# A change to a kernel

A Trainium2 kernel in Tile. Each change is traced through the code before it is run; then its result is given, and at the end why.

## The inputs

The reference program's inputs, by name, type and shape:

~~~text
L0_attn_x: float32 [16, 256, 256]
L0_attn_wq: float32 [256, 256]
L0_attn_wk: float32 [64, 256]
L0_attn_wv: float32 [64, 256]
L0_attn_wo: float32 [256, 256]
L0_ffn_Wr: float32 [8, 256]
L0_ffn_Wg: float32 [8, 256, 128]
L0_ffn_Wu: float32 [8, 256, 128]
L0_ffn_Wd: float32 [8, 128, 256]
L0_ffn_Wg_s: float32 [256, 128]
L0_ffn_Wu_s: float32 [256, 128]
L0_ffn_Wd_s: float32 [128, 256]
L1_attn_qkv_w: float32 [3072, 256]
L1_attn_g_w: float32 [2048, 256]
L1_attn_b_w: float32 [16, 256]
L1_attn_gk_w: float32 [16, 256]
L1_attn_conv_w: float32 [3072, 4]
L1_attn_out_norm_w: float32 [128]
L1_attn_o_w: float32 [256, 2048]
L1_ffn_lut: float32 [16]
L1_ffn_gate_idx: int32 [688, 256]
L1_ffn_up_idx: int32 [688, 256]
L1_ffn_down_idx: int32 [256, 688]
~~~

## The kernel

This version passes the check below. Parts that the changes do not touch are left out, as marked.

~~~python
from contextlib import ExitStack
from itertools import cycle
import numpy as np
import concourse.bass as bass
import concourse.tile as tile
from concourse import mybir
from concourse._compat import with_exitstack
F32 = mybir.dt.float32
I32 = mybir.dt.int32
U8 = mybir.dt.uint8
F16 = mybir.dt.float16
BF16 = mybir.dt.bfloat16
# ... lines 13 to 15 left out
AX = mybir.AxisListType
PSUM = bass.MemoryType.PSUM
DRAM = bass.MemoryType.DRAM
P = 128
B, S, D = 16, 256, 256
NT = B * S // P
NSB = NT // 4
# ... lines 23 to 25 left out
NE, INTER0 = 8, 128
H1, KV1, DK = 16, 4, 128
G = H1 // KV1
LEVELS = (2, 4, 8, 16, 32)
XS = 2.0**12
WS, NS, OS, HS = 2.0**13, 2.0**10, 20.0, 0.5
PS0_BUFS = {"s": 3, "m": 3, "e": 1, "y": 1}
PS0_ROLE = {"s": "s", "t": "s", "p": "m", "n": "e", "v": "m", "o": "m", "r": "s", "e": "e", "y": "y", "l": "m", "g": "m"}
PS_BUFS = {"pr": 2, "fr": 3, "bk": 3}
# ... lines 35 to 37 left out
def bcast(ap, axis, n):
    shape = list(ap.shape)
    shape.insert(axis, n)
    return ap.unsqueeze(axis).to_broadcast(shape)
def weave(*parts):
    turns = sorted((lo + (hi - lo) * (k + 0.5) / n, at, g) for at, (g, n, lo, hi) in enumerate((*x, 0, 1)[:4] if len(x) == 2 else x for x in parts) if g is not None for k in range(n))
    for _, _, g in turns:
        next(g, None)
@with_exitstack
def kernel_body(ctx: ExitStack, tc: tile.TileContext, a, out):
    nc = tc.nc
    PE, ACT, DVE, POOL = nc.tensor, nc.scalar, nc.vector, nc.gpsimd
    persist = ctx.enter_context(tc.tile_pool(name="persist", bufs=1))
    dram = ctx.enter_context(tc.tile_pool(name="scratch", bufs=1, space=DRAM))
    psum = None
    ident = persist.tile([P, P], F32, tag="ident", name="ident")
    nc.sync.dma_start(out=ident, in_=a["ident"])
# ... lines 55 to 59 left out
        )
    load_x(slice(0, 2))
    neghalf = persist.tile([P, 16], F32, tag="neghalf", name="neghalf")
    POOL.memset(neghalf, -0.5)
    def rsqrt_(t, n):
        POOL.tensor_tensor(t, t, neghalf[:, :n], ALU.pow)
    identh = persist.tile([P, P], F16, tag="identh", name="identh")
    DVE.tensor_copy(identh, ident)
    def normed(pool, name, tiles, xn, scale):
# ... lines 69 to 75 stand in the diff
        DVE.tensor_scalar(rs, mv[:, :n, 1], EPS, None, ALU.add)
# ... lines 77 to 84 stand in the diff
    def three(ps, l, r):
        todo = [(c, m, n) for c in range(2) for m, n in ((0, 0), (0, 1), (1, 0))]
        for k, (c, m, n) in enumerate(todo):
            PE.matmul(ps, lhsT=l[m][:, c], rhs=r[n][:, c], start=k == 0, stop=k == len(todo) - 1)
    def normed_pair(pool, tiles, tag, bufs, bank, dt=F32R, scale=1):
        n, nm = len(tiles), f"{tag}_{tiles[0]}"
        xn = pool.tile([P, n, D], F32, tag="ln_xn", name=f"xn_{nm}", bufs=1)
        normed(pool, nm, tiles, [xn[:, i] for i in range(n)], scale)
        pair = [pool.tile([P, 2, n * P], dt, tag=f"{tag}{m}", name=f"{tag}{m}_{nm}", bufs=bufs) for m in range(2)]
        cs = 4 // n
        for c0 in range(0, 2, cs):
            pt = bank(f"xnp_{nm}_{c0}").rearrange("p (c t) -> p c t", c=cs)
            for c in range(cs):
                for i in range(n):
                    PE.transpose(pt[:, c, i * P : (i + 1) * P], xn[:, i, (c0 + c) * P : (c0 + c + 1) * P], ident)
            halve([t[:, c0 : c0 + cs] for t in pair], pt)
        return pair
    ones = persist.tile([P, P], F32, tag="ones", name="ones")
    POOL.memset(ones, 1.0)
    def greatest_of(p, bank, ts, name, sizes=()):
        n = len(ts)
        m = p.tile([P, n], F32, tag="mx", name=f"mx_{name}", bufs=2)
        for k, parts in enumerate(ts):
            mk = p.tile([P, len(parts)], F32, tag=f"mk{k}", name=f"mk_{name}_{k}", bufs=2)
            for l, t in enumerate(parts):
                t = t("max")
                DVE.tensor_reduce(mk[:, l : l + 1], t, AX.XY if len(t.shape) == 3 else AX.X, ALU.max, apply_absolute_value=True)
                yield
            DVE.tensor_reduce(m[:, k : k + 1], mk, AX.X, ALU.max)
# ... lines 114 to 116 left out
        PE.transpose(pm[:n, :P], m, ident)
        mt = p.tile([n, 1], F32, tag="mt", name=f"mt_{name}", bufs=2)
        DVE.tensor_reduce(mt, pm[:n, :P], AX.X, ALU.max)
        diag = p.tile([n, n], F32, tag="diag", name=f"diag_{name}", bufs=2)
        DVE.tensor_scalar(diag, ident[:n, :n], mt[:, 0:1], None, ALU.mult)
        pb = bank(f"pb_{name}")
        PE.matmul(pb[:, :n], lhsT=ones[:n, :], rhs=diag, start=True, stop=True)
# ... lines 124 to 126 left out
    def scales(p, most, name, bufs=2):
        n = most.shape[-1]
        up, down = (p.tile([P, n], F32, tag=f"{k}_{name[:2]}", name=f"{k}_{name}", bufs=bufs) for k in ("up", "down"))
        DVE.reciprocal(up, most)
        DVE.tensor_scalar(up, up, WS, None, ALU.mult)
        DVE.tensor_scalar(down, most, 1.0 / (WS * NS), None, ALU.mult)
        return up, down
    def split(pair, t, scale):
        ACT.activation(pair[0], t, AF.Copy, scale=scale)
        DVE.scalar_tensor_tensor(pair[1], t, scale, pair[0], ALU.mult, ALU.subtract)
# ... lines 137 to 140 left out
            except StopIteration as e:
                return e.value
    wl = {k: dram.tile([cols, rows], F32, tag=f"wl_{k}", name=f"wl_{k}") for k, rows, cols in LOOKED_UP}
    def lookups(pool, bank):
        R, L = P // NLUT, 688
        def small(n, shape, dt=F32):
            return pool.tile([P] + shape, dt, tag=f"lk_{n}", name=f"lk_{n}", bufs=1)
        lut, value, entry, rest = small("lut", [1]), small("value", [1]), small("entry", [R]), small("rest", [R])
# ... lines 149 to 160 stand in the diff
            flat[name] = dram.tile([P, 2 * L], BF16, tag=f"ix_{name}", name=f"ix_{name}")
            src = a[name].rearrange("(p m) -> p m", p=P)
            for at in range(0, 2 * L, L):
                ix = pool.tile([P, L], I32, tag="lk_w", name=f"ix_{name}_{at}", bufs=1)
                xb = pool.tile([P, L], BF16, tag="lk_o", name=f"xb_{name}_{at}")
                nc.sync.dma_start(out=ix, in_=src[:, at : at + L])
                POOL.tensor_copy(xb, ix)
                nc.sync.dma_start(out=flat[name][:, at : at + L], in_=xb)
                yield
        for name, rows, cols in LOOKED_UP:
            n = rows // R
            for c in range(0, cols, P):
                m = min(P, cols - c)
                src = flat[name].rearrange("p m -> (p m)")[c * rows : (c + m) * rows].rearrange("(r m) -> r m", r=R)
                w = pool.tile([P, L], F32, tag="lk_w", name=f"lk_w_{name}_{c}", bufs=1)[:m, :rows].rearrange("p (r n) -> p r n", r=R)
                step = L // m
                for k0 in range(0, n, step):
                    ks = min(step, n - k0)
                    xb = pool.tile([P, L], BF16, tag="lk_x", name=f"xr_{name}_{c}_{k0}")[:, : ks * m]
# ... lines 180 to 189 stand in the diff
    onw, onw_size, most_conv = (persist.tile([P, 1], F32, tag=n, name=n) for n in ("onw", "onw_size", "most_conv"))
    beta = persist.tile([P, NT, H1], F32, tag="beta", name="beta")
    xd = [[dram.tile([P, 2, 512], F16, tag=f"xd{s}_{n}", name=f"xd{s}_{n}") for n in range(2)] for s in range(NSB)]
    al_d, dc_d = (dram.tile([NT, H1, P], F32, tag=n, name=n) for n in ("al_d", "dc_d"))
    ws = {}
    halves = lambda k, cols=slice(None): [a[k][c * P : (c + 1) * P, cols] for c in range(2)]
    def weights(j, p, one, stage):
        home = persist if j % 2 == 0 else p
        tile = lambda name, shape, dt=F32: home.tile([P] + shape, dt, tag=name, name=f"{name}_{j}", bufs=1)
        sources = lambda name, srcs: [lambda use, n=n, src=src: stage(f"{name}_{use}_{n}", src) for n, src in enumerate(srcs)]
        wqkv = [tile(f"wqkv{n}", [2, (G + 2) * P], F16) for n in range(2)]
        blocks = [(slice(G * j * P, G * (j + 1) * P), slice(0, G * P))]
        blocks += [(slice(at * P, (at + 1) * P), slice(to * P, (to + 1) * P)) for at, to in ((H1 + j, G), (H1 + KV1 + j, G + 1))]
        parts = sources(f"q{j}", [t for cols, _ in blocks for t in halves("qkvT", cols)])
        most = yield from greatest_of(p, one, [parts], f"q_{j}")
        up, down = scales(home, most, f"q_{j}", 1)
        for n, part in enumerate(parts):
            split([w[:, n % 2, blocks[n // 2][1]] for w in wqkv], part("split"), up[:, 0:1])
            yield
        cv = tile("cv", [G + 2, 4])
        for n, (at, to, m) in enumerate(((G * j, 0, G), (H1 + j, G, 1), (H1 + KV1 + j, G + 1, 1))):
            DVE.tensor_scalar(cv[:, to : to + m, :], conv[:, at : at + m, :], down[:, 0:1], None, ALU.mult)
        sv = tile("sv", [2])
        DVE.tensor_tensor(sv[:, 0:1], most[:, 0:1], most_conv, ALU.mult)
        DVE.tensor_scalar(sv[:, 0:1], sv[:, 0:1], 1e-12, 1e12, ALU.max, ALU.min)
        DVE.reciprocal(sv[:, 0:1], sv[:, 0:1])
        DVE.tensor_tensor(sv[:, 1:2], sv[:, 0:1], sv[:, 0:1], ALU.mult)
        DVE.tensor_scalar(sv[:, 1:2], sv[:, 1:2], DK * EPS, None, ALU.mult)
        ws[j] = dict(wqkv=wqkv, cv=cv, sv=sv)
        wg = [tile(f"wga{n}", [2, G * P], F16) for n in range(2)]
        wo = [tile(f"woa{n}", [G, D], F16) for n in range(2)]
        parts = sources(f"g{j}", halves("gT", slice(G * j * P, G * (j + 1) * P)) + [a["oT"][(G * j + h) * P : (G * j + h + 1) * P, :] for h in range(G)])
        most = yield from greatest_of(p, one, [parts[:2], parts[2:]], f"g_{j}", [(1, onw_size)])
        up, down = scales(home, most, f"g_{j}", 1)
        out = tile("outs", [3])
        DVE.tensor_tensor(out[:, 2:3], up[:, 1:2], onw, ALU.mult)
        for n, part in enumerate(parts):
            if n < 2:
                split([w[:, n] for w in wg], part("split"), up[:, 0:1])
            else:
                split([w[:, n - 2] for w in wo], part("split"), out[:, 2:3])
            yield
        DVE.tensor_scalar(out[:, 0:1], up[:, 0:1], OS / WS, None, ALU.mult)
        DVE.scalar_tensor_tensor(out[:, 1:2], down[:, 1:2], NS / OS, most[:, 0:1], ALU.mult, ALU.mult)
        ws[j].update(wg=wg, wo=wo, gdown=down, out=out)
    def gates(p, one):
        nc.sync.dma_start(out=conv, in_=a["conv"].rearrange("(n p) k -> p n k", p=P))
        nc.sync.dma_start(out=onw, in_=a["onw"].unsqueeze(1))
        DVE.scalar_tensor_tensor(onw_size, onw, -1.0, onw, ALU.mult, ALU.max)
        st = p.tile([P, 2, 2 * H1], F32, tag="ga", name="st_bgk", bufs=1)
        nc.sync.dma_start(out=st, in_=a["bgkT"].rearrange("(c p) n -> p c n", p=P))
        most = yield from greatest_of(p, one, [[lambda use: st], [lambda use: conv]], "bg")
        up, down = scales(p, most, "bg", 1)
# ... lines 243 to 259 stand in the diff
            DVE.tensor_scalar(l, e, 1.0, None, ALU.add)
            DVE.tensor_scalar(bt, z[:, :, :H1], 0.0, None, ALU.is_ge)
            DVE.tensor_tensor(bt, bt, e[:, :, :H1], ALU.max)
            DVE.reciprocal(l[:, :, :H1], l[:, :, :H1])
# ... lines 264 to 280 stand in the diff
        wpool = l0.enter_context(tc.tile_pool(name="w0", bufs=1))
        p = l0.enter_context(tc.tile_pool(name="a", bufs=2))
        def bank(name, tag, dt=F32):
            return psum.tile([P, 512 if dt == F32 else 1024], dt, tag=PS0_ROLE[tag], name=name, bufs=PS0_BUFS[PS0_ROLE[tag]])
        def load(name, shape, src, queue=nc.scalar):
            t = wpool.tile(list(shape), F32, tag=name, name=f"w_{name}")
            queue.dma_start(out=t, in_=src)
            return t
        def load_pair(name, shape, srcs):
            pair = [wpool.tile([P] + list(shape), F32R, tag=f"{name}{m}", name=f"w_{name}{m}") for m in range(2)]
            for n, (at, src) in enumerate(srcs):
                hi, lo = (at(t) for t in pair)
                st = p.tile([P, 512], F32, tag="e32", name=f"st_{name}_{n}", bufs=3)
                st = st[:, : hi.shape[1] * hi.shape[2]].rearrange("p (c n) -> p c n", c=hi.shape[1])
                nc.sync.dma_start(out=st, in_=src)
                halve((hi, lo), st)
            return pair
# ... lines 298 to 300 left out
        cos_t, sin_t, cosk_t, sink_t = (load(k, [P, S], a[k], nc.sync) for k in ("cos", "sin", "cosk", "sink"))
        mb = []
        for n in ("cmask", "cmaskT"):
            st = p.tile([P, P], F32, tag="t1", name=f"st_{n}", bufs=1)
            nc.sync.dma_start(out=st, in_=a[n])
            mb.append(wpool.tile([P, P], BF16, tag=n, name=f"w_{n}"))
            DVE.tensor_copy(mb[-1], st)
        identb = wpool.tile([P, P], BF16, tag="identb", name="identb")
        DVE.tensor_copy(identb, ident)
        Qt, Kt, V, qd, kd = [], [], [], [], []
        zero, one_ = (p.tile([P, S], BF16, tag=n, name=n, bufs=1) for n in ("zero", "one"))
        POOL.memset(zero, 0.0)
        POOL.memset(one_, 1.0)
        for n in range(3):
            Qt.append(wpool.tile([P, 4, 4, 2, P], BF16, tag=f"Qt{n}", name=f"Qt{n}"))
            Kt.append(wpool.tile([P, 2, 4, S], BF16, tag=f"Kt{n}", name=f"Kt{n}"))
# ... lines 317 to 321 left out
            qd.append(dram.tile([51, 2, 16 * S], BF16, tag=f"qd{n}", name=f"qd{n}"))
            kd.append(dram.tile([6, 8, 2, 2, 4 * S], BF16, tag=f"kd{n}", name=f"kd{n}"))
            nc.sync.dma_start(out=qd[n][48:].rearrange("n f (h t) -> (n f h) t", t=S), in_=zero[:96])
        for n in range(4):
            V.append(wpool.tile([P, 2, KV0, 25], BF16, tag=f"V{n}", name=f"V{n}"))
            POOL.memset(V[n][:, :, :, 0:1], 1.0)
        def prepare(b):
            if b + 1 < B:
                load_x(slice(2 * b + 2, 2 * b + 4))
            xT = normed_pair(p, range(2 * b, 2 * b + 2), "xT1", 1, lambda n: bank(n, "p"))
# ... lines 332 to 353 left out
            parts = both.bitcast(BF16).rearrange("p (m n t) -> p m n t", m=3, n=3)
# ... lines 355 to 380 left out
        def greatest(b):
# ... lines 382 to 388 left out
            nm = p.tile([P, 2, 32], F32, tag="nm", name=f"nm_{b}")
            for g in range(KV0):
                g2, half = g // 2, g % 2
                at = 16 * half + 4 * g2
# ... lines 393 to 398 left out
                for r2 in (0, 2):
# ... lines 400 to 403 left out
                    DVE.tensor_reduce(nm[:, 1, at + r2 : at + r2 + 2], ps, AX.X, ALU.max, negate=True)
                    yield
            np_ = p.tile([P, 2, 3, 32], BF16, tag="np", name=f"np_{b}", bufs=1)
            rest = p.tile([P, 2, 32], F32, tag="nr", name=f"nr_{b}", bufs=1)
            DVE.tensor_copy(np_[:, :, 0], nm)
            DVE.tensor_tensor(rest, nm, np_[:, :, 0], ALU.subtract)
            DVE.tensor_copy(np_[:, :, 1], rest)
            DVE.tensor_tensor(np_[:, :, 2], rest, np_[:, :, 1], ALU.subtract)
# ... lines 412 to 414 left out
            nt = p.tile([96, S], BF16, tag="nt", name=f"nt_{b}", bufs=1)
            DVE.tensor_copy(nt, pt[:96, :S])
            nd = dram.tile([96, S], BF16, tag="nd", name=f"nd_{b}", bufs=2)
# ... lines 418 to 422 left out
        def attention(b):
            qt, kt, v = Qt[b % 3], Kt[b % 3], V[b % 4]
            on = p.tile([P, 2, D], F32, tag="on", name=f"on_{b}", bufs=1)
            def weights(g):
                g2, half = g // 2, g % 2
                eh, el = [], []
                for n, (k, i) in enumerate(((0, 0), (0, 1), (1, 1))):
                    ps = bank(f"t_{b}_{g}_{n}", "t").rearrange("p (r q) -> p r q", r=4)
                    PE.matmul(ps, lhsT=kt[:, half, g2, k * P : (k + 1) * P], rhs=qt[:, g2, :, i, :], start=True, stop=k != i)
                    if k == i:
                        PE.matmul(ps, lhsT=identb, rhs=bcast(mb[1], 1, 4), start=False, stop=True)
                    e32 = p.tile([P, 4, P], F32, tag="e32", name=f"e32_{b}_{g}_{n}", bufs=3)
                    ACT.activation(e32, ps, AF.Exp, scale=SC0)
                    for name, es in (("eh", eh), ("el", el)):
                        es.append(p.tile([P, 4, P], F16, tag=name, name=f"{name}_{b}_{g}_{n}", bufs=5))
                    ACT.activation(eh[n], ps, AF.Exp, scale=SC0)
# ... lines 439 to 463 stand in the diff
            pt = bank(f"oT_{b}", "o")
            for i in range(2):
                for c in range(2):
                    PE.transpose(pt[:, c * S + i * P : c * S + (i + 1) * P], on[:, i, c * P : (c + 1) * P], ident)
            halve([t.rearrange("p c t -> p (c t)") for t in oT], pt)
            yield
            py = bank(f"y_{b}", "o").rearrange("p (i n) -> p i n", i=2)
            for i in range(2):
                three(py[:, i, :], [t[:, :, i * P : (i + 1) * P] for t in oT], wo)
# ... lines 473 to 502 stand in the diff
            DVE.tensor_tensor(d, top[1], top[0], ALU.subtract)
            ACT.activation(d, d, AF.Exp, scale=experts_down[0][:, 3:4])
            DVE.tensor_scalar(w1, d, 1.0, None, ALU.add)
# ... lines 506 to 527 stand in the diff
            last = b == B - 1
            y = bank(f"ye_{b}", "v" if last else "y").rearrange("p (i n) -> p i n", i=2)
            order = [NE] + list(range(NE))
            def up(e):
                if e < NE:
                    cb = p.tile([P, S], F32, tag="cb", name=f"cb_{b}_{e}", bufs=2)
                    nc.sync.dma_start(out=cb, in_=bcast(comb[e], 0, P))
                pgu = bank(f"pgu_{b}_{e}", "s" if last else "e").rearrange("p (n t) -> p n t", n=2)
                for n, w in enumerate((wg, wu)):
                    three(pgu[:, n], [t[:, e] for t in w], xT)
                h = p.tile([P, S], F32, tag="h", name=f"h_{b}_{e}")
# ... lines 539 to 549 stand in the diff
                for i in range(2):
                    for k, (m, n) in enumerate(((0, 0), (0, 1), (1, 0))):
                        PE.matmul(
                            y[:, i], lhsT=pair[m][:, i * P : (i + 1) * P], rhs=wd[n][:, e, :],
                            start=e == order[0] and i == k == 0, stop=e == order[-1] and i == 1 and k == 2)
            h = yield from up(order[0])
            for n, e in enumerate(order):
                nxt = (yield from up(order[n + 1])) if n < NE else None
                down(e, h)
                h = nxt
                yield
            xs = x[:, 2 * b : 2 * b + 2, :]
            DVE.scalar_tensor_tensor(xs, y, y_down[:, 0:1], xs, ALU.mult, ALU.add)
            yield
        wo = load_pair("wo", [2, D], [(whole, cpn(a["woT"]))])
        iota8 = load("iota8", [P, NE], a["iota8"].unsqueeze(0).to_broadcast([P, NE]))
        def pieces(name, rearr):
            def bring(src):
                def stage(use):
                    t = p.tile([P, 512], F32, tag="e32", name=f"st_{name}_{use}_{src.offset}", bufs=3)
                    t = t[:, : src.shape[1] * src.shape[2]].rearrange("p (c n) -> p c n", c=src.shape[1])
                    nc.sync.dma_start(out=t, in_=src)
                    return t
                return stage
            return [bring(rearr(a[name][e : e + 2])) for e in range(0, NE, 2)] + [bring(rearr(a[f"{name}_s"].unsqueeze(0)))]
        srcs = [pieces(n, lambda t: t.rearrange("e (c p) n -> p (e c) n", p=P)) for n in ("wg", "wu")]
        srcs.append(pieces("wd", lambda t: t.rearrange("e p n -> p e n")))
        wr32 = load("wr32", [P, 2, NE], cpn(a["wrT"]), nc.sync)
        half_down, y_down = (wpool.tile([P, 1], F32, tag=n, name=n) for n in ("half_down", "y_down"))
        experts_down = []
        def pair_of(name, shape):
            return [wpool.tile([P] + shape, F16, tag=f"{name}{m}", name=f"w_{name}{m}") for m in range(2)]
        wg, wu, wd, wr = pair_of("wg", [NE + 1, 2, INTER0]), pair_of("wu", [NE + 1, 2, INTER0]), pair_of("wd", [NE + 1, D]), pair_of("wr", [2, NE])
        def expert_weights():
            most = yield from greatest_of(p, lambda n: bank(n, "r"), srcs + [[lambda use: wr32]], "experts")
            up_, down = scales(wpool, most, "experts", 1)
            experts_down.append(down)
            DVE.tensor_scalar(half_down, down[:, 0:1], 0.5, None, ALU.mult)
            DVE.tensor_tensor(y_down, most[:, 0:1], most[:, 1:2], ALU.mult)
            DVE.scalar_tensor_tensor(y_down, y_down, 1.0 / (HS * WS), most[:, 2:3], ALU.mult, ALU.mult)
            split(wr, wr32, up_[:, 3:4])
            for n in (NE // 2, *range(NE // 2)):
                for k, w in enumerate((wg, wu, wd)):
                    at = [t[:, 2 * n : min(2 * n + 2, NE + 1)] for t in w]
                    split(at if k == 2 else [t.rearrange("p e c n -> p (e c) n") for t in at], srcs[k][n]("split"), up_[:, k : k + 1])
                    yield
# ... lines 596 to 612 stand in the diff
        wpool = l3.enter_context(tc.tile_pool(name="w3", bufs=1))
        p = l3.enter_context(tc.tile_pool(name="c", bufs=2))
        NF, tags = len(FC), {"g": 2, "u": 2, "y": 2, "t": 2}
        def bank(name, tag):
            return psum.tile([P, 512], F32, tag=tag, name=name, bufs=tags[tag])
        def pairs(name, shape):
            return [wpool.tile([P] + shape, F32R, tag=f"{name}{m}", name=f"{name}{m}") for m in range(2)]
        wg1, wu1, wd1 = pairs("wg1", [2, NF * P]), pairs("wu1", [2, NF * P]), pairs("wd1", [NF, D])
        for pair, k in ((wg1, "gidx"), (wu1, "uidx")):
            for c in range(2):
# ... lines 623 to 625 left out
                halve([w[:, c] for w in pair], t)
        t = p.tile([P, NF, D], F32, tag="std", name="std", bufs=1)
        POOL.memset(t[:, NF - 1, :], 0.0)
        for n, (r0, rows) in enumerate(FC):
            nc.sync.dma_start(out=t[:rows, n, :], in_=wl["didx"][r0 : r0 + rows, :])
        halve(wd1, t)
        def up(s, xT, h):
            for n in range(NF):
                pg, pu = bank(f"fg_{s}_{n}", "g"), bank(f"fu_{s}_{n}", "u")
                for ps, w in ((pg, wg1), (pu, wu1)):
                    three(ps, [t[:, :, n * P : (n + 1) * P] for t in w], xT)
# ... lines 637 to 639 left out
                ACT.copy(h[0][:, n, :], sg)
                POOL.tensor_tensor(h[1][:, n, :], sg, h[0][:, n, :].bitcast(F32), ALU.subtract)
                yield
        def down(s, h):
            y = p.tile([P, 4, D], F32, tag="y", name=f"y_{s}")
            for i2 in range(2):
                py = bank(f"fy_{s}_{i2}", "y").rearrange("p (i n) -> p i n", i=2)
                for i in range(2):
                    at = slice((2 * i2 + i) * P, (2 * i2 + i + 1) * P)
                    todo = [(n, m, o) for n in range(NF) for m, o in ((0, 0), (0, 1), (1, 0))]
# ... lines 650 to 657 left out
        xT, last = ahead(0), None
        for s in range(NSB):
# ... lines 660 to 662 left out
            xT = ahead(s + 1) if s + 1 < NSB else None
            last = down(s, h)
        for _ in last:
# ... lines 666 to 670 left out
def gated_delta(tc, ctx, a, x, ident, identh, ones, psum, made, ws, weights, rsqrt_):
    nc = tc.nc
    PE, ACT, DVE, POOL = nc.tensor, nc.scalar, nc.vector, nc.gpsimd
    xd, al_d, dc_d, beta = made
    wp = ctx.enter_context(tc.tile_pool(name="w2", bufs=1))
    p = ctx.enter_context(tc.tile_pool(name="b", bufs=2))
    def bank(name, tag, dt=F32):
        return psum.tile([P, 512 if dt == F32 else 1024], dt, tag=tag, name=name, bufs=PS_BUFS[tag])
    one = lambda name: bank(name, "pr")
    def const(name, shape=(P, P), dt=F32):
# ... lines 681 to 698 left out
    def three(ps, w, wcols, xs, xcols, flip=False):
        todo = [(c, m, n) for c in range(2) for m, n in ((0, 0), (0, 1), (1, 0))]
        for k, (c, m, n) in enumerate(todo):
            l, r = w[m][:, c, wcols], xs[n][:, c, xcols]
            PE.matmul(ps, lhsT=r if flip else l, rhs=l if flip else r, start=k == 0, stop=k == len(todo) - 1)
    def project(s, j, xT, w, r):
        nm = f"{s}_{j}"
        eq = p.tile([P, 4, G], F32, tag="eq", name=f"eq_{nm}", bufs=3)
# ... lines 707 to 765 left out
        r.update(eq=eq)
        yield
    def decays(s, j, b, r):
        nm, hs = f"{s}_{j}_{b}", slice(G * j, G * j + G)
# ... lines 770 to 783 left out
    def front(s, j, b, pr, r):
        nm, A = f"{s}_{j}_{b}", r["A"]
# ... lines 786 to 807 left out
        X = p.tile([P, G, P, 2], F16, tag="X", name=f"X_{nm}")
# ... lines 809 to 811 left out
        for s_ in LEVELS:
            even = lambda t: t.rearrange("p h (n two e) c -> p h n two e c", two=2, e=s_)[:, :, :, 0]
            py = bank(f"Y_{nm}_{s_}", "fr").rearrange("p (c h n) -> p c h n", c=2, h=G)
            pz = bank(f"Z_{nm}_{s_}", "fr").rearrange("p (h n c) -> p h n c", c=2, h=G)
# ... lines 816 to 837 left out
        py = bank(f"Y_{nm}_64", "fr").rearrange("p (c h n) -> p c h n", c=2, h=G)
# ... lines 839 to 842 left out
        ACT.activation(Y, py, AF.Copy, scale=XS**-2)
# ... lines 844 to 849 left out
        pz = bank(f"Z_{nm}_64", "fr").rearrange("p (c h n) -> p c h n", c=2, h=G)
# ... lines 851 to 855 left out
        for c in range(2):
            pa = bank(f"qk_{nm}_{c}", "fr").rearrange("p (h t) -> p h t", h=G)
# ... lines 858 to 861 left out
    def back(s, j, b, pr, xT, w, r):
        nm = f"{s}_{j}_{b}"
# ... lines 864 to 899 left out
            DVE.scalar_tensor_tensor(f[:, c], f[:, c], 1.0 / DK, pr["eq"][:, 2 * b + c, :], ALU.mult, ALU.add)
# ... lines 901 to 905 left out
        def gated(c, O):
# ... lines 907 to 910 left out
            pair = half("gh", F16), half("gl", F16)
# ... lines 912 to 914 left out
        def add(c, pair):
            py = bank(f"y_{nm}_{c}", "bk")[:, :D]
            todo = [(h, m, n) for h in range(G) for m, n in ((0, 0), (0, 1), (1, 0))]
# ... lines 918 to 935 left out
        ks = ps("ks")
        per_head(lambda h: PE.matmul(ks[:, h, :], lhsT=kd[:, h, :], rhs=S0[:, h, :], start=True, stop=True))
        R, Rh = half("R"), half("Rh", F16)
# ... lines 939 to 953 left out
        pair = gated(0, O0)
# ... lines 955 to 958 left out
        pair = gated(1, O1)
# ... lines 960 to 964 left out
    xTs, prs, rs = {}, {}, {}
    def stage(name, src):
# ... lines 967 to 976 left out
    def unit(make, *more):
        def of(i):
            n, b = units[i]
            s, j = steps[n]
            yield from make(s, j, b, *[m[n] for m in more], *([ws[j]] if make is back else []), rs.setdefault(i, {}))
# ... lines 982 to 984 left out
    at = lambda i, lo, hi: (i + lo, i + hi)
# ... lines 986 to 1053 left out
~~~

## The check

Each version is built for the chip and then run in the instruction-level simulator with its race detector on. The run must end, and the outputs must be finite and agree with the reference within bounds. A version can fail by a data race, a semaphore race, a deadlock, NaN or inf, wrong values, a read of memory that it has not written, or a refusal by the build. The simulator fills memory that was never written with NaN and refuses most reads of bytes that still belong to an earlier tile. Tile gives a tile its slot at its first write; tiles of one tag take their slots in the order in which the code first writes them, while other ready work may be reordered; a deadlock over slots is found when the kernel is built. The race detector takes semaphore waits and drains, with what follows from them, as order. Queue order serves between TensorE's matmuls and transposes, except in the row-tile case below; on another engine it does not order a compute instruction's write after an earlier compute instruction's read, whatever the distance. It also counts as data races, when nothing orders them, two engines on one PSUM bank and 32-partition quadrant, reads included; two matmuls from different row tiles of one tiling mode into one bank and quadrant; and two Pool instructions in which different Q7 cores both read or both write the same 16 partitions, the cores being counted from each operand's start partition. A wait on an engine's compute instruction covers its earlier compute instructions. Most reads of SBUF or PSUM bytes last written under another tensor's name are refused, padding included.

## Change 1, to the kernel above

~~~diff
--- before.py
+++ after.py
@@ -69,7 +69,7 @@
         n = len(tiles)
         st = pool.tile([P, 4, 6], F32, tag="ln_st", name=f"st_{name}", bufs=2)
         mv = pool.tile([P, 4, 2], F32, tag="ln_mv", name=f"mv_{name}", bufs=2)
-        rs = pool.tile([P, 4], F32, tag="ln_rs", name=f"rs_{name}", bufs=2)[:, :n]
+        rs, shift = (pool.tile([P, 4], F32, tag=f"ln_{k}", name=f"{k}_{name}", bufs=2)[:, :n] for k in ("rs", "shift"))
         for i, t in enumerate(tiles):
             DVE.bn_stats(st[:, i, :], x[:, t, :])
             DVE.bn_aggr(mv[:, i, :], st[:, i, :])
@@ -77,8 +77,9 @@
         rsqrt_(rs, n)
         if scale != 1:
             DVE.tensor_scalar(rs, rs, scale, None, ALU.mult)
+        DVE.scalar_tensor_tensor(shift, mv[:, :n, 0], -1.0, rs, ALU.mult, ALU.mult)
         for i, t in enumerate(tiles):
-            DVE.tensor_scalar(xn[i], x[:, t, :], mv[:, i, 0:1], rs[:, i : i + 1], ALU.subtract, ALU.mult)
+            ACT.activation(xn[i], x[:, t, :], AF.Identity, bias=shift[:, i : i + 1], scale=rs[:, i : i + 1])
     def halve(pair, src):
         ACT.copy(pair[0], src)
         DVE.tensor_tensor(pair[1], src, pair[0].bitcast(F32) if pair[0].dtype == F32R else pair[0], ALU.subtract)
@@ -149,12 +150,12 @@
         nc.sync.dma_start(out=lut, in_=bcast(a["lut"], 1, R).unsqueeze(2))
         nc.sync.dma_start(out=value, in_=a["value"])
         nc.sync.dma_start(out=entry, in_=a["rows8"])
-        parts = small("parts", [R, 3], BF16)
+        parts = small("parts", [3, R], BF16)
         DVE.tensor_scalar(entry, entry, lut[:, 0:1], None, ALU.mult)
-        DVE.tensor_copy(parts[:, :, 0], entry)
-        DVE.tensor_tensor(rest, entry, parts[:, :, 0], ALU.subtract)
-        DVE.tensor_copy(parts[:, :, 1], rest)
-        DVE.tensor_tensor(parts[:, :, 2], rest, parts[:, :, 1], ALU.subtract)
+        DVE.tensor_copy(parts[:, 0], entry)
+        DVE.tensor_tensor(rest, entry, parts[:, 0], ALU.subtract)
+        DVE.tensor_copy(parts[:, 1], rest)
+        DVE.tensor_tensor(parts[:, 2], rest, parts[:, 1], ALU.subtract)
         yield
         flat = {}
         for name in wl:
@@ -180,10 +181,11 @@
                     nc.sync.dma_start(out=xb, in_=bcast(src[:, k0 * m : (k0 + ks) * m], 0, NLUT))
                     hot = pool.tile([P, L], BF16, tag="lk_o", name=f"hot_{name}_{c}_{k0}")[:, : ks * m]
                     DVE.tensor_scalar(hot, xb, value[:, 0:1], None, ALU.is_equal)
-                    ps = bank(f"lk_{name}_{c}_{k0}")[:m, : ks * R * 3].rearrange("p (k r n) -> p r k n", k=ks, n=3)
+                    ps = bank(f"lk_{name}_{c}_{k0}")[:m, : ks * R].rearrange("p (k r) -> p k r", k=ks)
                     for k in range(ks):
-                        PE.matmul(ps[:, :, k, :], lhsT=hot[:, k * m : (k + 1) * m], rhs=parts, start=True, stop=True)
-                    DVE.tensor_reduce(w[:, :, k0 : k0 + ks], ps, AX.X, ALU.add)
+                        for h in range(3):
+                            PE.matmul(ps[:, k], lhsT=hot[:, k * m : (k + 1) * m], rhs=parts[:, h], start=h == 0, stop=h == 2)
+                    ACT.copy(w[:, :, k0 : k0 + ks], ps.rearrange("p k r -> p r k"))
                     yield
                 nc.sync.dma_start(out=wl[name][c : c + m, :], in_=w.rearrange("p r n -> p (r n)"))
     conv = persist.tile([P, 24, 4], F32, tag="conv", name="conv")
@@ -243,17 +245,20 @@
         DVE.tensor_copy(most_conv, most[:, 1:2])
         bgk = [p.tile([P, 2, 2 * H1], F16, tag=f"bgk{n}", name=f"bgk{n}", bufs=1) for n in range(2)]
         split(bgk, st, up[:, 0:1])
-        def of(b):
-            xT = normed_pair(p, range(2 * b, 2 * b + 2), "xT3", 1, one, F16, NS)
-            for d, t in zip(xd[b // 2], xT):
-                nc.sync.dma_start(out=d[:, :, b % 2 * S : b % 2 * S + S], in_=t)
-            yield
-            pz = one(f"gz_{b}")[:, : 4 * H1].rearrange("p (i n) -> p i n", i=2)
-            for i in range(2):
+        def of(bs):
+            n, h = 2 * len(bs), 2 * len(bs) * H1
+            nm = bs[0]
+            xT = normed_pair(p, range(2 * nm, 2 * nm + n), "xT3", 1, one, F16, NS)
+            for k, b in enumerate(bs):
+                for d, t in zip(xd[b // 2], xT):
+                    nc.sync.dma_start(out=d[:, :, b % 2 * S : b % 2 * S + S], in_=t[:, :, k * S : k * S + S])
+            yield
+            pz = one(f"gz_{nm}")[:, : 2 * h].rearrange("p (i n) -> p i n", i=n)
+            for i in range(n):
                 three(pz[:, i, :], [t[:, :, i * P : (i + 1) * P] for t in xT], bgk)
-            parts = p.tile([P, 4, 2, 2 * H1], F32, tag="ga", name=f"ga_{b}", bufs=1)
-            z, e, l, g = (parts[:, n] for n in range(4))
-            g, bt = g[:, :, :H1], beta[:, 2 * b : 2 * b + 2, :]
+            parts = p.tile([P, 4, n, 2 * H1], F32, tag="ga", name=f"ga_{nm}", bufs=1)
+            z, e, l, g = (parts[:, k] for k in range(4))
+            g, bt = g[:, :, :H1], beta[:, 2 * nm : 2 * nm + n, :]
             DVE.tensor_scalar(z, pz, down[:, 0:1], None, ALU.mult)
             DVE.scalar_tensor_tensor(e, z, -1.0, z, ALU.mult, ALU.min)
             ACT.activation(e, e, AF.Exp)
@@ -264,17 +269,17 @@
             DVE.tensor_tensor(bt, bt, l[:, :, :H1], ALU.mult)
             ACT.activation(l[:, :, H1:], l[:, :, H1:], AF.Ln)
             DVE.scalar_tensor_tensor(g, z[:, :, H1:], 0.0, l[:, :, H1:], ALU.min, ALU.subtract)
-            gd = p.tile([P, 2 * H1], F32, tag="gd", name=f"gd_{b}", bufs=1)
-            ACT.activation(gd.rearrange("p (i h) -> p i h", i=2), g, AF.Exp, scale=1.0 / 16.0)
-            yield
-            pa = one(f"gc_{b}")
-            PE.transpose(pa[: 2 * H1, :P], gd, ident)
-            al, dc = p.tile([2 * H1, 2 * P], F32, tag="al", name=f"al_{b}", bufs=1).rearrange("p (n t) -> n p t", n=2)
-            DVE.tensor_copy(al, pa[: 2 * H1, :P])
-            DVE.tensor_tensor_scan(dc, al, ones[: 2 * H1, :], 1.0, ALU.mult, ALU.mult)
+            gd = p.tile([P, 4 * H1], F32, tag="gd", name=f"gd_{nm}", bufs=1)[:, :h]
+            ACT.activation(gd.rearrange("p (i h) -> p i h", i=n), g, AF.Exp, scale=1.0 / 16.0)
+            yield
+            pa = one(f"gc_{nm}")
+            PE.transpose(pa[:h, :P], gd, ident)
+            al, dc = p.tile([4 * H1, 2 * P], F32, tag="al", name=f"al_{nm}", bufs=1)[:h].rearrange("p (n t) -> n p t", n=2)
+            DVE.tensor_copy(al, pa[:h, :P])
+            DVE.tensor_tensor_scan(dc, al, ones[:h, :], 1.0, ALU.mult, ALU.mult)
             DVE.memset(al[:, 0:1], 0.0)
             for d, t in ((al_d, al), (dc_d, dc)):
-                nc.sync.dma_start(out=d[2 * b : 2 * b + 2].rearrange("i h t -> (i h) t"), in_=t)
+                nc.sync.dma_start(out=d[2 * nm : 2 * nm + n].rearrange("i h t -> (i h) t"), in_=t)
             yield
         return of
     def layer0(l0):
@@ -439,25 +444,30 @@
                     POOL.tensor_tensor(el[n], e32, eh[n], ALU.subtract)
                     yield
                 return eh, el
-            def values(g, eh, el):
-                po = bank(f"po_{b}_{g}", "v")[:, :200].rearrange("p (i h n) -> p i h n", i=2, h=4)
+            def values(g, eh, el, po):
+                g2 = g % 2
                 for r in range(4):
                     for i, parts in enumerate((((0, 0),), ((1, 0), (2, 1)))):
                         todo = [(e[n][:, r, :], v[:, k, g, :m]) for n, k in parts for e, m in ((eh, 25), (el, 17))]
                         for at, (l, w) in enumerate(todo):
-                            PE.matmul(po[:, i, r, : w.shape[-1]], lhsT=l, rhs=w, start=at == 0, stop=at == len(todo) - 1)
-                sums = p.tile([P, 2, 4, 8], F32, tag="sums", name=f"sums_{b}_{g}", bufs=1)
-                rinv = p.tile([P, 2, 4], F32, tag="rinv", name=f"rinv_{b}_{g}", bufs=1)
+                            PE.matmul(po[:, i, g2, r, : w.shape[-1]], lhsT=l, rhs=w, start=at == 0, stop=at == len(todo) - 1)
+                if g2 == 0:
+                    return
+                sums = p.tile([P, 2, 8, 8], F32, tag="sums", name=f"sums_{b}_{g}", bufs=1)
+                po = po.rearrange("p i g h n -> p i (g h) n")
                 DVE.tensor_reduce(
                     sums.rearrange("p i h d -> p (i h) d"),
                     po[:, :, :, 1:].rearrange("p i h (n d) -> p (i h) d n", n=3), AX.X, ALU.add)
-                DVE.reciprocal(rinv, po[:, :, :, 0])
+                DVE.reciprocal(po[:, :, :, 0], po[:, :, :, 0])
+                at = 32 * (g - 1)
                 DVE.tensor_tensor(
-                    on[:, :, 32 * g : 32 * g + 32].rearrange("p i (h d) -> p i h d", d=8), sums, bcast(rinv, 3, 8), ALU.mult)
+                    on[:, :, at : at + 64].rearrange("p i (h d) -> p i h d", d=8), sums, bcast(po[:, :, :, 0], 3, 8), ALU.mult)
             e = yield from weights(0)
             for g in range(KV0):
                 nxt = (yield from weights(g + 1)) if g + 1 < KV0 else None
-                values(g, *e)
+                if g % 2 == 0:
+                    po = bank(f"po_{b}_{g}", "v")[:, :400].rearrange("p (i g h n) -> p i g h n", i=2, g=2, h=4)
+                values(g, *e, po)
                 yield
                 e = nxt
             oT = [p.tile([P, 2, S], F32R, tag=f"oT{m}", name=f"oT{m}_{b}", bufs=1) for m in range(2)]
@@ -473,30 +483,31 @@
             xb = x[:, 2 * b : 2 * b + 2, :]
             DVE.tensor_tensor(xb, xb, py, ALU.add)
             yield
-        def route(b, xT):
+        def route(bs, xT):
+            b, n, T = bs[0], 2 * len(bs), S * len(bs)
             pr = bank(f"pr_{b}", "r")
-            three(pr[:NE, :S], wr, xT)
-            lT = p.tile([P, S], F32, tag="h", name=f"lT_{b}")[:NE]
-            DVE.tensor_copy(lT, pr[:NE, :S])
-            pl = bank(f"pl_{b}", "r")[:, : 2 * NE].rearrange("p (i e) -> p i e", i=2)
-            for i in range(2):
+            three(pr[:NE, :T], wr, xT)
+            lT = p.tile([P, 512], F32, tag="e32", name=f"lT_{b}", bufs=3)[:NE, :T]
+            DVE.tensor_copy(lT, pr[:NE, :T])
+            pl = bank(f"pl_{b}", "r")[:, : n * NE].rearrange("p (i e) -> p i e", i=n)
+            for i in range(n):
                 PE.transpose(pl[:, i, :], lT[:, i * P : (i + 1) * P], ident[:NE, :NE])
             yield
-            def small(n, w=NE):
-                return p.tile([P, 2, w], F32, tag=f"rt_{n}", name=f"rt_{n}_{b}", bufs=1)
+            def small(k, w=NE):
+                return p.tile([P, 4, w], F32, tag=f"rt_{k}", name=f"rt_{k}_{b}", bufs=1)[:, :n]
             l1, l2 = small("l1"), small("l2")
             DVE.tensor_copy(l1, pl)
             top, hot = [], []
-            for n, l in enumerate((l1, l2)):
-                m, eq, first, one = small(f"m{n}", 1), small(f"eq{n}"), small(f"f{n}", 1), small(f"one{n}")
+            for k, l in enumerate((l1, l2)):
+                m, eq, first, one = small(f"m{k}", 1), small(f"eq{k}"), small(f"f{k}", 1), small(f"one{k}")
                 DVE.tensor_reduce(m[:, :, 0], l, AX.X, ALU.max)
-                DVE.tensor_tensor(eq, l, m.to_broadcast([P, 2, NE]), ALU.is_equal)
-                DVE.tensor_tensor(eq, eq, bcast(iota8, 1, 2), ALU.mult)
+                DVE.tensor_tensor(eq, l, m.to_broadcast([P, n, NE]), ALU.is_equal)
+                DVE.tensor_tensor(eq, eq, bcast(iota8, 1, n), ALU.mult)
                 DVE.tensor_reduce(first[:, :, 0], eq, AX.X, ALU.max)
-                DVE.tensor_tensor(one, eq, first.to_broadcast([P, 2, NE]), ALU.is_equal)
+                DVE.tensor_tensor(one, eq, first.to_broadcast([P, n, NE]), ALU.is_equal)
                 top.append(m)
                 hot.append(one)
-                if n == 0:
+                if k == 0:
                     DVE.scalar_tensor_tensor(l2, one, -1e30, l1, ALU.mult, ALU.add)
                 yield
             d, w1, w2 = small("d", 1), small("w1", 1), small("w2", 1)
@@ -506,22 +517,25 @@
             DVE.reciprocal(w1, w1)
             DVE.tensor_tensor(w2, d, w1, ALU.mult)
             cs = small("cs")
-            DVE.tensor_tensor(cs, hot[0], w1.to_broadcast([P, 2, NE]), ALU.mult)
-            DVE.tensor_tensor(hot[1], hot[1], w2.to_broadcast([P, 2, NE]), ALU.mult)
+            DVE.tensor_tensor(cs, hot[0], w1.to_broadcast([P, n, NE]), ALU.mult)
+            DVE.tensor_tensor(hot[1], hot[1], w2.to_broadcast([P, n, NE]), ALU.mult)
             DVE.tensor_tensor(cs, cs, hot[1], ALU.add)
             pc = bank(f"pc_{b}", "r")
-            for i in range(2):
+            for i in range(n):
                 PE.transpose(pc[:NE, i * P : (i + 1) * P], cs[:, i, :], ident)
-            cT = p.tile([P, S], F32, tag="h", name=f"cT_{b}")[:NE]
-            ACT.copy(cT, pc[:NE, :S])
-            cd = dram.tile([NE, S], F32, tag="cd", name=f"cd_{b}", bufs=2)
-            nc.sync.dma_start(out=cd, in_=cT)
+            cT = p.tile([P, 512], F32, tag="e32", name=f"cT_{b}", bufs=3)[:NE, :T]
+            ACT.copy(cT, pc[:NE, :T])
+            cd = dram.tile([NE, 2 * S], F32, tag="cd", name=f"cd_{b}", bufs=2)
+            nc.sync.dma_start(out=cd[:, :T], in_=cT)
             return cd
         routed = {}
-        def ready(b):
-            xT = normed_pair(p, range(2 * b, 2 * b + 2), "xT2", 2, lambda n: bank(n, "r"), F16, NS)
-            yield
-            routed[b] = xT, (yield from route(b, xT))
+        def ready(bs):
+            xT = normed_pair(p, range(2 * bs[0], 2 * bs[-1] + 2), "xT2", 2, lambda n: bank(n, "r"), F16, NS)
+            yield
+            cd = yield from route(bs, xT)
+            for k, b in enumerate(bs):
+                at = slice(k * S, (k + 1) * S)
+                routed[b] = [t[:, :, at] for t in xT], cd[:, at]
             yield
         def experts(b):
             xT, comb = routed.pop(b)
@@ -539,11 +553,11 @@
                 ACT.activation(h, pgu[:, 0], AF.Tanh, scale=half_down[:, 0:1])
                 yield
                 DVE.scalar_tensor_tensor(h, h, 1.0, pgu[:, 1], ALU.add, ALU.mult)
-                DVE.scalar_tensor_tensor(h, pgu[:, 0], 0.5 * HS / (WS * NS) ** 2, h, ALU.mult, ALU.mult)
                 if e < NE:
                     POOL.tensor_tensor(h, h, cb, ALU.mult)
+                DVE.scalar_tensor_tensor(pgu[:, 1], pgu[:, 0], 0.5 * HS / (WS * NS) ** 2, h, ALU.mult, ALU.mult)
                 pair = [p.tile([P, S], F16, tag=f"h{m}", name=f"h{m}_{b}_{e}") for m in range(2)]
-                halve(pair, h)
+                halve(pair, pgu[:, 1])
                 yield
                 return pair
             def down(e, pair):
@@ -596,17 +610,27 @@
         of = []
         def ready_gates():
             of.append((yield from gates(p, lambda n: bank(n, "g"))))
-        def to_gates(b):
-            yield from of[0](b)
+        def to_gates(bs):
+            yield from of[0](bs)
         def stage(name, src):
             t = p.tile([P, 512], F32, tag="e32", name=f"st_{name}", bufs=3)[:, : src.shape[-1]]
             nc.sync.dma_start(out=t, in_=src)
             return t
-        STREAMS = ((prepare, 7, -3.4, -2.4), (greatest, 26, -1.7, -0.55), (attention, 34, 0, 0.9), (ready, 5, 1.3, 1.75), (experts, 28, 1.75, 2.65), (to_gates, 3, 2.65, 3.15))
+        STREAMS = ((prepare, 7, -3.4, -2.4), (greatest, 26, -1.7, -0.55), (attention, 34, 0, 0.9))
+        TOGETHER = [(0,)] + [(b, b + 1) for b in range(1, B - 3, 2)] + [(b,) for b in range(B - 3, B)]
+        READY, EXPERTS, GATES = (5, 1.15, 1.5), (28, 1.5, 2.4), (3, 3.3, 3.8)
+        TAIL = {B - 3: ((1.3, 1.6), (2.05, 2.85), (2.85, 3.15)), B - 2: ((1.2, 1.5), (1.8, 2.5), (2.5, 2.8)), B - 1: ((0.95, 1.1), (1.45, 2.1), (2.1, 2.4))}
         LOOK, LOAD, EXW, GTW = (120, 1, 16), (26, 5, 16), (31, -2.4, 1), (3, 1, 1.2)
-        TAIL = {B - 2: ((1.2, 1.5), (1.5, 2.3), (2.3, 2.6)), B - 1: ((0.95, 1.1), (1.1, 1.9), (1.9, 2.2))}
-        at = lambda b, k: TAIL[b][k - 3] if k > 2 and b in TAIL else STREAMS[k][2:]
-        weave(*((make(b), n, *(b + t for t in at(b, k))) for b in range(B) for k, (make, n, *_) in enumerate(STREAMS)), (lookups(p, lambda n: bank(n, "l")), *LOOK), (weights(0, p, lambda n: bank(n, "g"), stage), *LOAD), (expert_weights(), *EXW), (ready_gates(), *GTW))
+        todo = [(make(b), n, b + lo, b + hi) for b in range(B) for make, n, lo, hi in STREAMS]
+        for bs in TOGETHER:
+            b, n = bs[-1], len(bs)
+            (r0, r1), (e0, e1), (g0, g1) = TAIL[b] if b in TAIL else (READY[1:], EXPERTS[1:], GATES[1:])
+            todo.append((ready(bs), READY[0], b + r0, b + r1))
+            for k in range(n):
+                at = b + e0 + k * (e1 - e0)
+                todo.append((experts(bs[k]), EXPERTS[0], at, at + e1 - e0))
+            todo.append((to_gates(bs), GATES[0], b + g0, b + g1))
+        weave(*todo, (lookups(p, lambda n: bank(n, "l")), *LOOK), (weights(0, p, lambda n: bank(n, "g"), stage), *LOAD), (expert_weights(), *EXW), (ready_gates(), *GTW))
     def attention1(l1):
         gated_delta(tc, l1, a, x, ident, identh, ones, psum, (xd, al_d, dc_d, beta), ws, weights, rsqrt_)
     def ffn(l3):
~~~

### Trace

1. Hunks in order.
 - normed: new tag ln_shift; xn now comes from ACT Identity with bias and scale instead of DVE subtract/multiply.
 - lookups: parts becomes [3, R]; three accumulating matmuls into ps[:, k]; an ACT copy replaces the reduce.
 - gates: of(bs) takes one or two blocks; ln_xn and xT3 reach four tiles, ga, gd and al grow, and the DRAM writes to xd, al_d and dc_d are sliced.
 - attention: one po bank (role m) serves two groups, the reciprocal is in place in PSUM, and rinv is gone.
 - route/ready: up to 512 tokens; lT and cT move from tag h to e32; cd is [NE, 2S]; xT2 doubles in width.
 - experts: the product goes to pgu[:, 1] in PSUM, and halve reads it there.
 - schedule: TOGETHER, READY, EXPERTS, GATES and a new TAIL.

2. normed. shift = (-mean)·rs, and Identity gives rs·x + shift = (x-mean)·rs. With scale != 1, rs is scaled before shift is formed, so both terms carry it. Columns :n of mv and rs are written first. ACT takes [P,1] bias and scale pointers. Values hold.

3. lookups. For each k, h = 0,1,2 open, add and close one group before the next k starts. A start clears the bank's bits, not the data of earlier k, and no earlier group is open. hot is [P, m] and parts[:, h] is [P, R], giving [m, R]. The copy permutes (k r) to (r k) to match w[:, :, k0:k0+ks]. `ps` is ks·R columns, fewer than before.

4. gates. For bs=(1,2): n=4, h=64, T=512. normed_pair has cs=1 and uses two banks of 512 fp32, which is exactly one bank each. Block 1 goes to xd[0] columns 256:512 and block 2 to xd[1] columns 0:256. pz needs 2·64=128 columns. gd[:, :64] transposes to 64 partitions; al is [64, 2, 128]; al_d[2:6] has 4·16 rows. Shapes agree, and every written slice precedes its read.

5. attention. po is 2·2·4·25=400 columns, within 512. Strides are i=200, (g h)=25, so "(i h)" merges 8·25=200. Groups run one after another, each closed before the next start. Even g only writes; odd g reduces columns 1: and inverts column 0. The final multiply has a single PSUM tensor, po; sums is in SBUF. on[:, :, 32(g-1):+64] covers both groups. po holds one of three m slots over a few turns. Does any printed holder take the other two for as long? ye of block 15 is in "v" but starts after attention(15) ends at 15.9. prepare's m tiles lie partly in lines left out.

6. route. For two blocks pr[:NE, :512] fills one bank; pl uses 32 columns; pc uses four 128-column transposes. e32 tiles are [P,512], so the slices fit. cd[:, :T] is written, and cd[:, at] is read only inside T. TOGETHER is (0,), (1,2) ... (11,12), (13,), (14,), (15,), so every block has its entry.

7. experts arithmetic. Before: c·pgu0·(tanh+1)·pgu1·cb. Now: cb is multiplied on Pool into h (SBUF), then c·pgu0·h goes to pgu[:, 1]. The old pgu[:, 1] was consumed by the preceding DVE op through h. One PSUM tensor input, fp32 output, legal. ACT and DVE then both read the bank, and Tile orders same-bank accesses of two engines within a tensor. The bank (role e, one slot) is now held until halve ends, in the same turn as before.

8. Schedule. Each experts(b) has 2 + 8·3 + 1 + 1 = 28 yields, equal to its 28 turns. Turn k sits at lo+(hi-lo)(k+0.5)/28. The first sections of up(order[n+1]) fall at k=2+3n and its halve (first write of pair tags h0, h1) at k=3+3n; down(order[n]) is at k=4+3n for n≤7, down(order[8]) at 26, and the final read of y at 27. Pair 0 is first written at k=1.
 - Early trip: block 0 runs 1.5–2.4; block 1 (b=2, k=0) 3.5–4.4; block 2 4.4–5.3; block 3 5.5. No overlap.
 - Last pair: block 12 runs 14.4–15.3. Block 13 has TAIL (2.05, 2.85), so 15.05–15.85. These overlap by a quarter of a block.

9. Does the overlap fit the slots? ye has role y with one buffer (block 13 is not last). The pair tags h0/h1 carry no bufs argument, so pool "a" gives two. Turn by turn:
 - 15.0911, block 12 k=21: pair 12/7 written.
 - 15.0929, block 13 k=1: pair 13/0 written.
 - 15.1232, block 12 k=22: down 12/6.
 - 15.1500, block 13 k=3: pair 13/1 written.
 - 15.1786, block 13 k=4: down 13/0, first write of ye_13.
 - 15.1875, block 12 k=24: pair 12/8 written.
 - 15.2196 and 15.2518: down 12/7 and 12/8; 15.2839: ye_12 read.
 ye_13 appearing before ye_12's end is not fatal alone, since ready work may be reordered. Down 12/7 may be moved ahead and free a slot for pair 13/1. But pair 12/8 is fourth in tag order, after 13/0 and 13/1, which then hold both slots. It needs 13/0 or 13/1 released; each is released by a down into ye_13; ye_13 needs the only y slot; ye_12 gives that up only after down 12/8; and that reads pair 12/8. The cycle closes, and no reordering breaks it, because tag order is fixed.

10. Cross-check against the old times. Block 13 ran 14.75–15.65 and block 14 15.5–16.3. Pair 13/8 came at 15.5375 and pair 14/0 at 15.5429, so the last pair preceded the new block's pairs. Only the final DVE read of ye_13 (15.634) followed ye_14's first write (15.629), needing no new pair slot. The old overlap had no cycle.

11. Remaining tail. Block 13's pair 8 comes at 15.75 and block 14 starts at 15.8, so no repeat there. xT2 (two slots): tile 14 is first written at 15.23, after block 12's last xT read at 15.155. Gates of 12 start at 15.38, after x is updated at 15.284. SBUF grows by roughly 10 KiB; the total cannot be formed from the printed lines.

12. Weighing. Arithmetic, shapes and PSUM groups hold. The overlap of experts(12) with experts(13) makes a closed wait over h0/h1 (two slots) and y (one slot), certain on every schedule that respects tag order. The forecast is that the build reports a slot deadlock. A space refusal is the only rival, and it is unsupported by the printed lines.

Verdict before the run: it deadlocks (chance of passing: 4 in 100).

### Result

The version deadlocked.

~~~text
DeadlockException: Deadlock detected!
Tile ye_13_17872 (needed by I-18008, InstMatmult from kernel.py::566) is waiting for a slot of tag 'y' of pool 'ps_layer0' (bufs=1); all of that tag's slots are held by ye_12_17191.
Tile pgu_13_1_18044 (needed by I-18045, InstMatmult from kernel.py::89) is waiting for a slot of tag 'e' of pool 'ps_layer0' (bufs=1); all of that tag's slots are held by pgu_12_7_17968.
Tile cb_13_3_18287 (needed by I-18288, InstDMACopy from kernel.py::548) is waiting for a slot of tag 'cb' of pool 'a' (bufs=2); all of that tag's slots are held by cb_13_1_18042, cb_13_2_18166.
Tile h0_12_7_18017 (needed by I-18019, InstTensorCopy from kernel.py::84) is waiting for a slot of tag 'h0' of pool 'a' (bufs=2); all of that tag's slots are held by h0_13_0_17962, h0_13_8_17915.
Tile t_15_4_2_18457 (needed by I-18458, InstMatmult from kernel.py::436) is waiting for a slot of tag 's' of pool 'ps_layer0' (bufs=3); all of that tag's slots are held by t_15_3_2_18276, t_15_4_0_18386, t_15_4_1_18401.
Tile eh_15_3_2_18281 (needed by I-18283, InstActivation from kernel.py::443) is waiting for a slot of tag 'eh' of pool 'a' (bufs=5); all of that tag's slots are held by eh_15_2_0_18038, eh_15_2_1_18069, eh_15_2_2_18109, eh_15_3_0_18188, eh_15_3_1_18253.
If the tiles on a line above must be live at the same time, raise bufs= for their tag or give some of them another tag.
  line 1075, in kernel: nc = build(arrays)
  line 1069, in build: with tile.TileContext(nc, schedule_with_timeline_sim=True) as tc:
~~~

## Trying a fix

Steps 8 and 9 found it. The message counts experts where step 9 counts turns: h0_13_8 and h0_13_0 are its pairs 13/0 and 13/1, h0_12_7 its pair 12/8, and ye_13 waits on ye_12. A repair must start block 13 after block 12's last turn.

~~~diff
--- before.py
+++ after.py
@@ -620,5 +620,5 @@
         TOGETHER = [(0,)] + [(b, b + 1) for b in range(1, B - 3, 2)] + [(b,) for b in range(B - 3, B)]
         READY, EXPERTS, GATES = (5, 1.15, 1.5), (28, 1.5, 2.4), (3, 3.3, 3.8)
-        TAIL = {B - 3: ((1.3, 1.6), (2.05, 2.85), (2.85, 3.15)), B - 2: ((1.2, 1.5), (1.8, 2.5), (2.5, 2.8)), B - 1: ((0.95, 1.1), (1.45, 2.1), (2.1, 2.4))}
+        TAIL = {B - 3: ((1.3, 1.6), (2.3, 2.85), (2.85, 3.15)), B - 2: ((1.2, 1.5), (1.8, 2.5), (2.5, 2.8)), B - 1: ((0.95, 1.1), (1.45, 2.1), (2.1, 2.4))}
         LOOK, LOAD, EXW, GTW = (120, 1, 16), (26, 5, 16), (31, -2.4, 1), (3, 1, 1.2)
         todo = [(make(b), n, b + lo, b + hi) for b in range(B) for make, n, lo, hi in STREAMS]
~~~

Block 13 now spans 15.3 to 15.85: its first turn, 15.310, follows ye_12's last read at 15.284. Its last pair comes at 15.781 and its last read of y at 15.840, while block 14 first writes y at 15.9125. Blocks 14 and 15 overlap only in final turns, after pair 14/7 at 16.4125, and ye_15 uses another role. The slots for xT2 still come free in time. The SBUF total and lines left out remain the risk. Chance of passing: 86 in 100.

The patched version passed the check.

The pass confirms that the later start removes the deadlock, and that space suffices in the check; the patched version was not run on a chip. It cures the fault and gives up only the new overlap of `experts(12)` with `experts(13)`. "must start block 13 after block 12's last turn" is too strong: pair 12/8 ahead of pair 13/1 is enough for this cycle. Another place is `bufs` of the pair tags, which was not run. The forecast's "pair 14/7" counts by expert; by turn it is 14/8.

## Why change 1 failed

The rule that decides the case is in the check's text: tiles of one tag are first written in code order, so a newer block's pairs cannot step aside for the older block's last pair.

Before the change `experts(12)` ran from 13.75 to 14.65 and `experts(13)` began at 14.75. In the old 13/14 overlap the last pair still came before the new block's first, and in the old 14/15 overlap `ye_15` used role "m".

On a chip. The build stops while the instructions are being ordered, so no program exists and nothing reaches a chip.

The trace in hindsight. The forecast was right, and step 9 decided it. The turn times recount exactly, as does the 28-yield total in step 8.

Step 10 covers only the old 13/14 overlap. The old 14/15 overlap (16.1 to 16.3) goes unmentioned there.

The result bears out that no reordering escapes the cycle. The patched version's pass settles the open space total of step 11 and the slots left partly unseen in step 5, as far as the check goes. Step 5 rested partly on left-out lines of `prepare`.

To carry over. When a change shifts the turn windows of a woven schedule so that two blocks overlap, list the first writes of every shared tag in turn order. Check whether a tile of the older block queues behind newer tiles that hold all slots of its tag, and whose release needs a slot that the older block gives up only after it has used that tile.
